# A change to a kernel

A Trainium2 kernel in raw Bass. Each change is traced through the code before it is run; then its result is given, and at the end why.

## The inputs

From the reference program:

~~~python
kernel_name = 'mk_seq_postln_d1_jaxref_r8_20e676'
_drawn_inputs = setup_inputs
def setup_inputs(seed: int=0):
    np.random.seed(seed)
    _w = jnp.asarray
    def _L0_attn_setup():
        import jax, jax.numpy as jnp
        import numpy as np
        N_HEAD = 32
        ROPE_BASE = 10000.0
        def _rope_cos_sin(T, n_elem, dtype):
            theta = 1.0 / ROPE_BASE ** (jnp.arange(0, n_elem, 2, dtype=dtype) / n_elem)
            seq_idx = jnp.arange(T, dtype=dtype)
            idx_theta = jnp.outer(seq_idx, theta)
            idx_theta2 = jnp.concatenate([idx_theta, idx_theta], axis=-1)
            return (jnp.cos(idx_theta2), jnp.sin(idx_theta2))
        def _apply_rope(x, cos, sin):
            d2 = x.shape[-1] // 2
            rot = jnp.concatenate([-x[..., d2:], x[..., :d2]], axis=-1)
            return x * cos + rot * sin
        key = jax.random.key(seed)
        k1, k2, k3, k4 = jax.random.split(key, 4)
        B, T, C = (1, 256, 512)
        s_in = 1.0 / np.sqrt(C)
        return {'x': jax.random.normal(k1, (B, T, C), jnp.float32), 'w_attn': jax.random.normal(k2, (3 * C, C), jnp.float32) * s_in, 'w_proj': jax.random.normal(k3, (C, C), jnp.float32) * s_in, 'adapter_wte': jax.random.normal(k4, (10, C), jnp.float32), 'gating': jnp.ones((1,), jnp.float32)}
    _L0_attn_in = _L0_attn_setup()
    def _L0_ffn_setup():
        import jax, jax.numpy as jnp
        import numpy as np
        TOP_K = 2
        SCALING = 32.0 / 64.0
        key = jax.random.key(seed)
        ks = jax.random.split(key, 6)
        Bsz, S, Din, Dout, R, E = (4, 256, 512, 512, 64, 16)
        x = jax.random.normal(ks[0], (Bsz, S, Din), dtype=jnp.float32)
        base_w = jax.random.normal(ks[1], (Dout, Din), dtype=jnp.float32) * 0.02
        base_b = jax.random.normal(ks[2], (Dout,), dtype=jnp.float32) * 0.02
        A = jax.random.normal(ks[3], (R, Din), dtype=jnp.float32) * (1.0 / np.sqrt(Din))
        B = jax.random.normal(ks[4], (E, Dout, R), dtype=jnp.float32) * 0.02
        router_w = jax.random.normal(ks[5], (E, Din), dtype=jnp.float32) * 0.02
        return {'x': x, 'base_w': base_w, 'base_b': base_b, 'A': A, 'B': B, 'router_w': router_w}
    _L0_ffn_in = _L0_ffn_setup()
    _d = {'L0_attn_x': _L0_attn_in['x'], 'L0_attn_w_attn': _L0_attn_in['w_attn'], 'L0_attn_w_proj': _L0_attn_in['w_proj'], 'L0_attn_adapter_wte': _L0_attn_in['adapter_wte'], 'L0_attn_gating': _L0_attn_in['gating'], 'L0_ffn_base_w': _L0_ffn_in['base_w'], 'L0_ffn_base_b': _L0_ffn_in['base_b'], 'L0_ffn_A': _L0_ffn_in['A'], 'L0_ffn_B': _L0_ffn_in['B'], 'L0_ffn_router_w': _L0_ffn_in['router_w']}
    _x0 = _d['L0_attn_x']
    _d['L0_attn_x'] = jax.random.normal(jax.random.fold_in(jax.random.key(seed), 1), (2, 1024, 512), dtype=_x0.dtype)
    del _x0
    return _d
def setup_inputs(seed=0):
    import zlib
    import numpy as np
    out = dict(_drawn_inputs(seed))
    spreads = {}
    factors = {'L0_ffn_base_b': 3.179}
    for name, (base, spread) in spreads.items():
        noise = np.random.default_rng([zlib.crc32(name.encode()), seed]).standard_normal(out[name].shape)
        drawn = base * np.exp(spread * noise) if base else spread * noise
        out[name] = jnp.asarray(drawn.astype(out[name].dtype))
    for name, factor in factors.items():
        out[name] = (out[name] * factor).astype(out[name].dtype)
    return out
~~~

## The kernel

This version passes the check below. Parts that the changes do not touch are left out, as marked.

~~~python
from contextlib import ExitStack
import concourse.bass as bass
from concourse import mybir
F32 = mybir.dt.float32
F32R = mybir.dt.float32r
I32 = mybir.dt.int32
ALU = mybir.AluOpType
ACT = mybir.ActivationFunctionType
AX = mybir.AxisListType
NB, T, C, H = 2, 1024, 512, 32
HD = C // H
J = 10
E, R = 16, 64
P = 128
CC = C // P
TT = 512
NTT = T // TT
BANK = 512
HG = 4
GB = H // HG
G = NB * GB
QT = T // P
PARTS = 2
TERMS = [(0, 0), (1, 0), (0, 1)]
KR = len(TERMS) * HD
KX = KR + 2
HALF = P // 2
NEG = -3.0e38
# ... lines 29 to 34 stand in the diff
MAX_BANKS = [
    [(0, 0, 1), (2, 0, 3)],
    [(1, 0, 2), (5, 4, 2)],
    [(3, 0, 4)],
    [(4, 0, 4)],
    [(4, 4, 1), (6, 4, 3)],
    [(5, 0, 4)],
    [(6, 0, 4)],
    [(7, 0, 4)],
    [(7, 4, 4)],
]
NMB = len(MAX_BANKS)
JOINED, EXCESS = 7, 8
BANK_ORDER = [[[2, 1, 0, 3, EXCESS, 5, JOINED, 4, 6], [2, 0, 6, 1, 5, 4, EXCESS, 3, JOINED]],
              [[2, 4, EXCESS, 3, 6, 0, 5, JOINED, 1], [3, 4, 6, 0, 5, EXCESS, 2, 1, JOINED]]]
EXCESS_FROM = 4
EXCESS_LAG = 1
NEGATE_AT = 22
NMX = HG * NMB
LEAD = 8
ROWS_LAG = 2
CHUNKS = G // 2
def width(hf, kb):
    return min(BANK, (hf + 1) * BANK - kb * P)
def whole(hf, kb):
    return [[(h, hf, kb, 0)] for h in range(HG)]
def joint(hf, kb, kb2):
    return [[(h, hf, kb, 0), (h, hf, kb2, width(hf, kb))] for h in range(HG)]
def halves(*blocks):
    return [[(h, hf, kb, 0), (h + 2, hf, kb, width(hf, kb))] for hf, kb in blocks for h in range(2)]
TILE_STEPS = [whole(0, 0), halves((0, 2), (1, 6)), joint(0, 1, 3), whole(1, 0), joint(1, 5, 7), whole(1, 1),
              whole(1, 4), whole(1, 2), whole(1, 3)]
NS = len(TILE_STEPS)
SCORE_BANKS = HG * NS
SCORE_BUFS, MAX_BUFS, PT_BUFS = 3, 4, 6
PLACE = {(hf, kb, h): (st, i, col) for st, chunks in enumerate(TILE_STEPS) for i, pieces in enumerate(chunks)
         for h, hf, kb, col in pieces}
assert all(sum(width(hf, kb) for _, hf, kb, _ in pieces) == BANK for chunks in TILE_STEPS for pieces in chunks)
VALUE_STEPS = [(0, [0]), (0, [2]), (0, [1, 3]), (1, [0]), (1, [6]), (1, [5, 7]), (1, [1]), (1, [4]), (1, [2]), (1, [3])]
NPV = len(VALUE_STEPS)
LAST_VALUE = [max(i for i, (hf, _) in enumerate(VALUE_STEPS) if hf == half_) for half_ in range(2)]
def tile_of(i):
    hf, kbs = VALUE_STEPS[i]
# ... lines 78 to 100 left out
assert all(a < b for a, b in zip(VALUES_AT, VALUES_AT[1:])) and VALUES_AT[-1] - SCORE_BANKS < VALUES_AT[0]
assert COPY_AT[0] < VALUES_AT[LAST_VALUE[0] + 1]
assert COPY_AT[1] - SCORE_BANKS < VALUES_AT[0] and COPY_AT[0] < SCORE_BANKS <= COPY_AT[1]
# ... lines 104 to 111 left out
def place_slots():
# ... lines 113 to 122 left out
    assert slot == SLOTS and tiles == NMX
# ... lines 124 to 141 left out
assert len(EXCESS_CHUNK) == HG and all(max_tile(n)[0] == 1 for n in EXCESS_CHUNK)
# ... lines 143 to 189 left out
def drive_tiles(eng, step):
    for j in range(4):
        step(j, j % 2)
    with eng.Fori(0, NTC // 2 - 3) as i:
        for k in range(2):
            step(2 * i + (4 + k), k)
    for j in range(NTC - 2, NTC + 2):
        step(j, j % 2)
def build(nc, d):
    with ExitStack() as ctx:
        def sem(name):
            return ctx.enter_context(nc.semaphore(name))
        def psum(name, cols, dt=F32):
            return ctx.enter_context(nc.psum_tensor(name, [P, cols], dt))
        def sb(stack, name, shape, dt=F32):
            return stack.enter_context(nc.sbuf_tensor(name, shape, dt))
        q_parts = nc.dram_tensor("q_parts", (NB * H, PARTS, HD, T), F32, kind="Internal").ap()
        dens = nc.dram_tensor("dens", (2, T // BANK, HG, BANK), F32, kind="Internal").ap()
        k_parts = nc.dram_tensor("k_parts", (NB * H, PARTS, HD, T), F32, kind="Internal").ap()
        ident = sb(ctx, "ident", [P, P])
        ones = sb(ctx, "ones", [4 * QT, P], F32R)
        cmask = sb(ctx, "cmask", [P, BANK])
        mx = [sb(ctx, f"mx{i}", [P, 2, HG, QT]) for i in range(3)]
        mall = sb(ctx, "mall", [P, HG * QT])
        mneg = sb(ctx, "mneg", [P, 2, 2, 2 * QT], F32R)
        mrow = [sb(ctx, f"mrow{i}", [2 * HG * QT, P], F32R) for i in range(3)]
        with ExitStack() as v:
            v_all = sb(v, "v_all", [P, G, QT, HG * HD])
        b_low = sb(ctx, "b_low", [P, 4, CC, C], F32R)
        y_all = sb(ctx, "y_all", [P, CC, NB * T])
        with ExitStack() as a:
            cs = sb(a, "cs", [P, 2, T])
            rope = [sb(a, f"rope{i}", [P, 2, TT]) for i in range(2)]
            rtmp = [sb(a, f"rtmp{i}", [P, TT]) for i in range(2)]
            xh, xl = [None, None], [None, None]
            for i in range(2):
                xh[i] = sb(a, f"xh{i}", [P, CC, TT], F32R)
                xl[i] = sb(a, f"xl{i}", [P, CC, TT], F32R)
            wqh = sb(a, "wqh", [P, CC, 2 * C], F32R)
            wql = sb(a, "wql", [P, CC, 2 * C], F32R)
            wvh = sb(a, "wvh", [P, CC, C], F32R)
            wvl = sb(a, "wvl", [P, CC, C], F32R)
            xs = sb(a, "xs", [P, 2, TT])
            part = [sb(a, f"part{i}", [P, PARTS, 2, TT], F32R) for i in range(2)]
            pat = [sb(a, f"pat{i}", [80, 4, P]) for i in range(2)]
            gate = sb(a, "gate", [P, 1])
            akm = sb(a, "akm", [P, 16])
            avm = sb(a, "avm", [80, 8])
            akbd = sb(a, "akbd", [P, 2, 2, 16, J])
            avbd = sb(a, "avbd", [80, 4, P])
            asum = sb(a, "asum", [P, 4, H])
            with ExitStack() as a0:
                at_raw = sb(a0, "at_raw", [P, CC, J])
                ath = sb(a0, "ath", [P, CC, 80], F32R)
                atl = sb(a0, "atl", [P, CC, 80], F32R)
            with ExitStack() as a1:
                asb = [sb(a1, f"asb{i}", [P, H, J]) for i in range(2)]
                pa = [sb(a1, f"pa{i}", [P, H, J]) for i in range(4)]
        bc = ctx.enter_context(ExitStack())
# ... lines 249 to 262 stand in the diff
            ks[i] = sb(bc, f"ks{i}", [P, 2, T], F32R)
        vb = [sb(bc, f"vb{i}", [P, QT, HG, VW]) for i in range(2)]
        yts = sb(bc, "yts", [P, T])
        yv = sb(bc, "yv", [P, T])
        rspread = sb(bc, "rspread", [P, T])
        den = sb(bc, "den", [P, T // 32])
        rden = sb(bc, "rden", [P, T // 32])
        nq = sb(bc, "nq", [P, 2, P], F32R)
        def rows_of(buf, i, dt=F32R):
            dims = "p a t" if len(buf.shape) == 3 else "p a b c"
            flat = buf[:].rearrange(f"{dims} -> p ({dims[2:]})")
            return (flat if flat.dtype == dt else flat.bitcast(dt))[:, i * C:(i + 1) * C]
        yth, ytl = ([rows_of(qs[2], 2 * n + i).rearrange("p (c n) -> p c n", c=CC) for i in range(2)] for n in range(2))
        gth_end, gtl_end = (qs[2][:, i].rearrange("p (c n) -> p c n", c=8) for i in range(2))
        def x_parts(t, m):
            return xth[m][:], xtl[m][:]
        def x_bank(t):
            return half(FF_BANK[1] if isinstance(t, int) and t == 0 else X_BANK)
        def router_bank(t):
            return half(PROJ_BANK if isinstance(t, int) and t == 0 else ROUTER_BANK)
        def g_halves(t):
            return [(0, CC), (CC, CC)] if isinstance(t, int) and t == NTC - 1 else [(0, 2 * CC)]
        def expanded(t):
            return (gth_end, gtl_end) if isinstance(t, int) and t == NTC - 1 else (gth[:], gtl[:])
        xin = [rows_of(vb[0], i, F32) for i in range(2)]
        ar_raw = cmask[:, 0:CC * (R + E)].rearrange("p (c n) -> p c n", c=CC)
        x1, xb = ([v_all[:].rearrange("p g q n -> p (g q n)")[:, (2 * n + i) * C:(2 * n + i + 1) * C] for i in range(2)] for n in range(2))
        wfh, wfl, wbh0 = (buf[:].rearrange("p r t -> p (r t)").rearrange("p (c n) -> p c n", c=CC)
                          for buf in (qs[1], ks[1], ks[2]))
        with ExitStack() as b:
            pt = [sb(b, f"pt{i}", [P, HG, BANK]) for i in range(PT_BUFS)]
        with ExitStack() as c:
            xth = [sb(c, f"xth{i}", [P, CC, P], F32R) for i in range(2)]
            xtl = [sb(c, f"xtl{i}", [P, CC, P], F32R) for i in range(2)]
            wbh1 = sb(c, "wbh1", [P, CC, C], F32R)
            gth, gtl = (sb(c, name, [P, 8, P], F32R) for name in ("gth", "gtl"))
            bias = sb(c, "bias", [P, C])
            gbuf = [sb(c, f"g{i}", [P, E, R]) for i in range(2)]
            outb = [sb(c, f"outb{i}", [P, C]) for i in range(2)]
        bank = [psum(f"bank{i}", 2 * 512) for i in range(4)]
        def half(i, dt=None):
            return bank[i // 2][:, 512 * (i % 2):512 * (i % 2) + 512]
        def max_out(use):
# ... lines 306 to 320 left out
        def S(name):
            if name not in s:
                s[name] = sem(name)
            return s[name]
# ... lines 325 to 358 left out
        def _(sp):
# ... lines 360 to 445 left out
            def move_y(g, i):
                r0, q0 = HALF * (g % 2), i * BANK
                sp.wait_ge(S("y_copied"), 2 * g + i + 1)
                if g >= 2:
                    sp.wait_ge(S("y_added"), HEAD["y_added"] + 2 * (g // 2 - 1) + i + 1)
                for h in range(HG):
                    sp.dma_start(yv[r0 + HD * h:r0 + HD * h + HD, q0:q0 + BANK], yts[VW * h:VW * h + HD, q0:q0 + BANK]
                                 ).then_inc(S(f"y{i}_moved"), 16)
            def spread_den(g):
                r0 = HALF * (g % 2)
                sp.wait_ge(S("den_inverted"), g + 1)
                if g >= 2:
                    sp.wait_ge(S("den_spread"), 16 * HG * (g - 1))
                sp.dma_start(dens[g % 2].rearrange("i h (a b) -> (i h a) b", b=T // 32), rden[:]).then_inc(S("den_stored"), 16)
                sp.wait_ge(S("den_stored"), 16 * (g + 1))
                for h in range(HG):
                    sp.dma_start(rspread[r0 + HD * h:r0 + HD * h + HD].rearrange("p (i c) -> p i c", c=BANK), dens[g % 2, :, h].partition_broadcast(HD)
                                 ).then_inc(S("den_spread"), 16)
            def sp_group(g):
                if g == G - 1:
                    sp.wait_ge(S("max_read"), reads_before(MAX_TOTAL))
                    sp.dma_start(ar_raw, d["arT"].rearrange("(c p) n -> p c n", p=P)).then_inc(S("ar_ld"), 16)
                    sp.wait_ge(S("pv_done"), (G - 1) * NPV)
                    load_xin(0, 0)
                    load_xin(1, 1)
                    sp.wait_ge(S("v_built"), G)
                    for n in (2, 3):
                        for c_ in range(CC):
                            load_weight(n, c_)
                if g + 2 < G:
                    load_group(g + 2, [0])
                if g > 0:
                    move_y(g - 1, 0)
                    move_den(g - 1, 1)
                    move_y(g - 1, 1)
                if g + 2 < G:
                    load_group(g + 2, [1])
                if g > 0:
                    spread_den(g - 1)
                move_den(g, 0)
                if g + 1 < G:
                    store_max(g + 1, use_of(g, ROWS_AT))
# ... lines 488 to 495 stand in the diff
                    sp.wait_ge(S("x1_built"), t - 1)
                sp.dma_start(xin[m], x_d[bass.ds(t * P, P), :]).then_inc(S(f"xin{m}"), 16)
            def store_out(t, m):
                sp.wait_ge(S("out_built"), t + 1)
                sp.dma_start(o_d[bass.ds(t * P, P), :], outb[m][:]).then_inc(S(f"ost{m}"), 16)
            for g in range(G):
                sp_group(g)
            sp.wait_ge(S("pv_done"), NPV * G)
            sp.dma_start(bias[:], d["base_b"].partition_broadcast(P)).then_inc(S("bias_ld"), 16)
            move_y(G - 1, 0)
            move_den(G - 1, 1)
            move_y(G - 1, 1)
            def sp_c(j, m):
                if isinstance(j, int) and j == 2:
                    spread_den(G - 1)
                if not isinstance(j, int) or 1 <= j < NTC - 1:
                    load_xin(j + 1, 1 - m)
                if not isinstance(j, int) or j >= 2:
                    store_out(j - 2, m)
            drive_tiles(sp, sp_c)
            for m in range(2):
                sp.wait_ge(S(f"ost{m}"), 16 * NTC // 2)
        @block.gpsimd
        def _(gp):
            gp.nop().then_inc(S("y_added"), HEAD["y_added"])
            gp.memset(ones[:].bitcast(F32), 1.0).then_inc(S("ones_set"), 1)
            gp.nop().then_inc(S("part_low"), HEAD["part_low"])
            def remainder(tau, j):
                gp.wait_ge(S("part_high"), 4 * tau + j + 1)
                gp.tensor_tensor(part[j % 2][:, 1], rope[j % 2][:], part[j % 2][:, 0], ALU.subtract).then_inc(S("part_low"), 1)
            def divide(k, i):
                g, n = 2 * k + 1, 2 * k + i
                q0 = i * BANK
                gp.wait_ge(S("den_spread"), 16 * HG * (g + 1))
                gp.wait_ge(S(f"y{i}_moved"), 16 * HG * (g + 1))
                gp.wait_ge(S("y_added"), HEAD["y_added"] + n)
                gp.tensor_tensor(yv[:, q0:q0 + BANK], yv[:, q0:q0 + BANK], rspread[:, q0:q0 + BANK], ALU.mult
                                 ).then_inc(S("y_divided"), 1)
                gp.wait_ge(S("y_divided"), n + 1)
                t0 = (k // CC) * T + q0
                ydst = y_all[:, k % CC, t0:t0 + BANK]
                gp.tensor_tensor(ydst, ydst, yv[:, q0:q0 + BANK], ALU.add).then_inc(S("y_added"), 1)
# ... lines 538 to 552 left out
            def split_y(t, m):
# ... lines 554 to 563 left out
                gp.tensor_tensor(ytl[m], src, yth[m], ALU.subtract).then_inc(S("y_low"), 1)
            def negate_q(g):
# ... lines 566 to 568 left out
                for par in range(2):
                    r0 = HALF * par
                    gp.tensor_scalar(nq[r0:r0 + KR], qs[slot_of(g + 1)][r0:r0 + KR, :, T - P:].bitcast(F32), -1.0, None, ALU.mult
# ... lines 572 to 578 left out
            def split_proj(c_):
# ... lines 580 to 582 left out
                gp.tensor_tensor(wpl[:, c_], wst[0][:, c_], wph[:, c_], ALU.subtract).then_inc(S("wp_low"), 1)
# ... lines 584 to 619 left out
            def add_bias(t, m):
# ... lines 621 to 625 left out
                gp.tensor_tensor(xb[m], x1[m], bias[:], ALU.add).then_inc(S("x1_biased"), 1)
            def expand(t, m):
                gp.wait_ge(S("combine"), t + 1)
# ... lines 629 to 631 left out
                gp.tensor_tensor(gbuf[m][:], comb[m][:].unsqueeze(2).to_broadcast([P, E, R]),
                                 hr[m][:].unsqueeze(1).to_broadcast([P, E, R]), ALU.mult).then_inc(S("g_built"), 1)
# ... lines 634 to 645 left out
        def _(act):
# ... lines 647 to 669 left out
            def exp_a(tau, a_):
                m = 4 * tau + a_
                act.wait_ge(S("adapter_shifted"), HEAD["adapter_shifted"] + m + 1)
                act.activation(asb[a_ % 2][:], asb[a_ % 2][:], ACT.Exp, scale=float(C) ** -0.5).then_inc(S("adapter_exp"), 1)
# ... lines 674 to 711 left out
                        to_pat(2, 0)
                        to_pat(3, 1)
                        to_chunks(4, y_out(0))
                        to_chunks(5, y_out(1))
                        first(tau, 2)
                        to_groups(6, v_out(2))
                        to_pat(7, 2)
                        to_pat(8, 3)
                        first(tau, 3)
                        to_groups(9, v_out(3))
                    else:
                        to_pat(4, 0)
                        to_pat(5, 1)
                        x_high(tau + 1, 1 - u, 1)
                        to_chunks(6, y_out(0))
                        to_chunks(7, y_out(1))
                        to_pat(8, 2)
                        to_pat(9, 3)
                        first(tau, 2)
                        first(tau, 3)
                    to_chunks(10, y_out(2))
                    to_chunks(11, y_out(3))
            act.wait_ge(S("part_high"), 4 * TILES)
            act.wait_ge(S("value_full"), NV * TILES)
            def evac_y(g, i):
                act.wait_ge(S("pv_done"), NPV * g + LAST_VALUE[i] + 1)
                if g > 0:
                    act.wait_ge(S(f"den{i}_moved"), 16 * g)
                    act.wait_ge(S(f"y{i}_moved"), 16 * HG * g)
                act.copy(yts[:, i * BANK:(i + 1) * BANK], values_out).then_inc(S("y_copied"), 1)
            def hi_x(t, m):
                act.wait_ge(S("x1_transposed"), t + 1)
                if isinstance(t, int) and t == 0:
                    act.wait_ge(S("pv_done"), (G - 1) * NPV + READ_UP[LAST_OF_PT[0]])
                act.copy(x_parts(t, m)[0].rearrange("p c n -> p (c n)"), x_bank(t)).then_inc(S("x1_high"), 1)
            def hi_g(t):
                act.wait_ge(S("g_transposed"), t + 1)
                if isinstance(t, int) and t == NTC - 1:
                    act.wait_ge(S("proj_full"), NTC)
                for c0, nc_ in g_halves(t):
                    act.copy(expanded(t)[0][:, c0:c0 + nc_].rearrange("p c n -> p (c n)"),
                             bank[0][:, c0 * P:(c0 + nc_) * P]).then_inc(S("g_high"), 1)
# ... lines 754 to 760 stand in the diff
                if i == 0:
                    act.wait_ge(S("v_built"), g + 1)
                    if slots_with(joined, g - 1):
                        act.wait_ge(S("max_read"), joins_read(g - 1))
                act.wait_ge(S("max_full"), use + 1)
                act.activation(excess_buf(g, EXCESS_HEADS[i]), max_out(use), ACT.Relu).then_inc(S("excess_copied"), 1)
            def act_group(g):
                for c in range(SCORE_BANKS):
                    st, h = divmod(c, HG)
                    n, k = g * SCORE_BANKS + c, NS * g + st
                    for i, slot in enumerate(slots_with(excess, g)):
                        if EXCESS_CHUNK[slot] == c:
                            copy_excess(g, i)
                    if c == copy_at(g)[0]:
                        evac_y(g, 0)
                    if c == COPY_AT[1] - SCORE_BANKS and g > 0:
                        evac_y(g - 1, 1)
                    if c == HG and g == 0:
                        for i in range(2):
                            act.wait_ge(S(f"pst{i}"), HEAD[f"pst{i}"] + 16 * 4 * TILES * 2)
                    if g == G - 1 and c == HIGH_X_AT:
                        hi_x(0, 0)
                    if g == G - 1 and c == ROUTER_EXP_AT:
                        router_exp(0, 0)
                    if h == 0 and k >= PT_BUFS:
                        act.wait_ge(S("pv_done"), NPV * ((k - PT_BUFS) // NS) + READ_UP[(k - PT_BUFS) % NS])
                    act.wait_ge(S("score_full"), n + 1)
                    act.activation(pt[k % PT_BUFS][:, h], score_out(g, c), ACT.Exp,
                                   scale=float(HD) ** -0.5).then_inc(S("exp_done"), 1)
            for g in range(G):
                act_group(g)
            evac_y(G - 1, 1)
            act.wait_ge(S("pv_done"), NPV * G)
            def act_c(j, m):
                sure = not isinstance(j, int)
                if not sure and j == 1:
                    hi_x(1, 1)
                if sure or 3 <= j <= NTC:
                    hi_x(j - 1, 1 - m)
                if not sure and j == 2:
                    hi_g(0)
                if sure or 3 <= j:
# ... lines 803 to 807 left out
        def _(ve):
# ... lines 809 to 813 left out
            def w_low(i):
                cs_, n0 = W_PIECES[i]
                ve.wait_ge(S("w_high"), i + 1)
                ve.tensor_tensor(W_PARTS[i][1], w_raw[:, cs_, n0:n0 + C], W_PARTS[i][0], ALU.subtract).then_inc(S("w_low"), 1)
            def x_low(tau, m, hf):
                ve.wait_ge(S("x_high"), HEAD["x_high"] + 2 * tau + hf + 1)
                ve.tensor_tensor(xl[m][:, 2 * hf:2 * hf + 2], xs[:],
                                 xh[m][:, 2 * hf:2 * hf + 2], ALU.subtract).then_inc(S("x_low"), 1)
            def x_low_first(c_):
# ... lines 823 to 826 left out
                ve.tensor_tensor(xl[0][:, c_], x_quarter(c_), xh[0][:, c_], ALU.subtract
# ... lines 828 to 833 left out
            ve.tensor_tensor(atl[:].rearrange("p c (h j) -> p c h j", j=J),
                             at_raw[:].unsqueeze(2).to_broadcast([P, CC, 8, J]),
                             ath[:].rearrange("p c (h j) -> p c h j", j=J), ALU.subtract).then_inc(S("adapter_low"), 1)
# ... lines 837 to 839 left out
            def spread_adapter():
# ... lines 841 to 843 left out
                ve.tensor_tensor(avbd[:].rearrange("p a (h e) -> p a h e", e=HD),
                                 half(7)[0:80].rearrange("p (a h e) -> p a h e", a=4, e=HD),
                                 avm[:].unsqueeze(1).unsqueeze(3).to_broadcast([80, 4, 8, HD]), ALU.mult
                                 ).then_inc(S("adapter_v_spread"), 1)
                ve.wait_ge(S("adapter_k_transposed"), 1)
                for hg in range(2):
                    for hf in range(2):
                        i = 2 * hg + hf
                        ve.tensor_tensor(akbd[:, hg, hf],
                                         akm[:].unsqueeze(2).to_broadcast([P, 16, J]),
                                         half(6)[:, 80 * i:80 * i + J].unsqueeze(1).to_broadcast([P, 16, J]),
                                         ALU.mult).then_inc(S("adapter_k_spread"), 1)
            def rotate(tau, u, j):
# ... lines 857 to 867 left out
                ve.tensor_tensor(ro[:, 0], a_, cos, ALU.mult).then_inc(S("unit_read"), 1)
                ve.tensor_tensor(rtmp[0][:], b_, sin, ALU.mult).then_inc(S("unit_read"), 1)
                ve.tensor_tensor(ro[:, 1], b_, cos, ALU.mult).then_inc(S("unit_read"), 1)
                ve.tensor_tensor(rtmp[1][:], a_, sin, ALU.mult).then_inc(S("unit_read"), 1)
                ve.wait_ge(S("unit_read"), HEAD["unit_read"] + 4 * (n + 1))
                ve.tensor_tensor(ro[:, 0], ro[:, 0], rtmp[0][:], ALU.subtract)
                ve.tensor_tensor(ro[:, 1], ro[:, 1], rtmp[1][:], ALU.add).then_inc(S("roped"), 1)
            def soft_shift(tau, a_):
# ... lines 876 to 879 left out
                ve.tensor_reduce(asum[:, 0], sc, AX.X, ALU.max).then_inc(S("adapter_step"), 1)
                ve.wait_ge(S("adapter_step"), n + 1)
                ve.tensor_tensor(asb[a_ % 2][:], sc, asum[:, 0].unsqueeze(2).to_broadcast([P, H, J]),
                                 ALU.subtract).then_inc(S("adapter_shifted"), 1)
            def soft_scale(tau, a_):
                m, n = 4 * tau + a_, SOFT_TILE * tau + soft_before(a_, 1)
                ve.wait_ge(S("adapter_exp"), m + 1)
                ve.tensor_reduce(asum[:, 1], asb[a_ % 2][:], AX.X, ALU.add).then_inc(S("adapter_step"), 1)
# ... lines 888 to 890 left out
                ve.tensor_scalar(asum[:, 3], asum[:, 2], gate[:, 0:1], None, ALU.mult).then_inc(S("adapter_step"), 1)
                ve.wait_ge(S("adapter_step"), n + 3)
                ve.tensor_tensor(pa[a_][:], asb[a_ % 2][:], asum[:, 3].unsqueeze(2).to_broadcast([P, H, J]),
                                 ALU.mult).then_inc(S("adapter_step"), 1)
            def max_bank(g, w, use):
# ... lines 896 to 899 left out
                if joined(g, w):
                    i = EXCESS_HEADS.index(h)
                    ve.wait_ge(S("excess_masked"), excess_before(g - 1) + i + 1)
                    ve.tensor_tensor_reduce(src, src, excess_buf(g - 1, h), 1.0, NEG, ALU.add, ALU.max,
# ... lines 904 to 906 left out
                for qt, k0, nk in pieces:
                    blk = src[:, col:col + nk * P]
                    if k0 + nk == qt + 1:
                        last = ve.tensor_tensor_reduce(blk, blk, cmask[:, BANK - nk * P:], 1.0, NEG, ALU.add, ALU.max,
                                                       mx[m][:, 0, h, qt:qt + 1])
                    else:
                        last = ve.tensor_reduce(mx[m][:, 1, h, qt:qt + 1], blk, AX.X, ALU.max)
                    col += nk * P
                last.then_inc(S("max_read"), 1)
            def max_rows(g, use):
# ... lines 917 to 919 left out
                ve.tensor_reduce(mall[:], mx[g % 3][:].rearrange("p s h q -> p (h q) s"), AX.X, ALU.max
# ... lines 921 to 923 left out
                ve.tensor_scalar(mneg[:, :, 0], rows, -1.0, None, ALU.mult).then_inc(S("max_neg_high"), 1)
                ve.wait_ge(S("max_neg_high"), g + 1)
                ve.scalar_tensor_tensor(out=mneg[:, :, 1], in0=rows, scalar=-1.0, in1=mneg[:, :, 0],
                                        op0=ALU.mult, op1=ALU.subtract).then_inc(S("max_negated"), 1)
# ... lines 928 to 994 left out
            def split(n):
# ... lines 996 to 998 left out
                ve.tensor_tensor(WEIGHTS[n][1], wst[n], WEIGHTS[n][0], ALU.subtract).then_inc(S("cweight_low"), 1)
            def lo_x(t, m):
                ve.wait_ge(S("x1_high"), t + 1)
                high, low = (part_.rearrange("p c n -> p (c n)") for part_ in x_parts(t, m))
                ve.tensor_tensor(low, x_bank(t), high, ALU.subtract).then_inc(S("x1_low"), 1)
            def lo_g(t):
                for i, (c0, nc_) in enumerate(g_halves(t)):
                    ve.wait_ge(S("g_high"), t + 1 + i)
                    high, low = (part_[:, c0:c0 + nc_].rearrange("p c n -> p (c n)") for part_ in expanded(t))
                    ve.tensor_tensor(low, bank[0][:, c0 * P:(c0 + nc_) * P], high, ALU.subtract).then_inc(S("g_low"), 1)
            def add_residual(t, m):
                ve.wait_ge(S("proj_full"), t + 1)
                ve.wait_ge(S(f"xin{m}"), 16 * ((t >> 1) + 1) if not isinstance(t, int) else 16 * (t // 2 + 1))
                ve.tensor_tensor(xin[m], xin[m], half(PROJ_BANK), ALU.add).then_inc(S("attn_summed"), 1)
            def add_ff(t, m):
                ve.wait_ge(S("ff_full"), t + 1)
                ve.wait_ge(S("x1_biased"), t + 1)
                ve.tensor_tensor(xb[m], xb[m], half(FF_BANK[m]), ALU.add).then_inc(S("ff_summed"), 1)
            def norms(j, m):
# ... lines 1018 to 1024 left out
                    ve.wait_ge(S("ff_summed"), j - 2)
                    work.append((1, xb[1 - m], outb[1 - m][:], "out_built"))
                k = [NORM_STEPS * j]
                def link(ins, alone=False):
                    ins.then_inc(S("norm_step"), 1)
                    k[0] = k[0] + 1
                    ve.wait_ge(S("norm_step"), k[0])
                    if not isinstance(k[0], int) and alone:
                        ve.sem_inc(S("carrier"), 1)
                c0, c1 = work[0][0], work[-1][0] + 1
                v, y, u = (sm[:, o + c0:o + c1] for o in (32, 34, 36))
                for c_, src, _, _ in work:
                    last = ve.bn_stats(sm[:, 16 + 6 * c_:22 + 6 * c_], src)
                link(last, alone=True)
                for c_, _, _, _ in work:
                    last = ve.bn_aggr(sm[:, 28 + 2 * c_:30 + 2 * c_], sm[:, 16 + 6 * c_:22 + 6 * c_])
                link(last)
                var = sm[:, 28:32].rearrange("p (c s) -> p c s", s=2)[:, c0:c1, 1:2].rearrange("p c s -> p (c s)")
                link(ve.tensor_scalar(v, var, EPS, None, ALU.add))
                link(ve.tensor_scalar(y.bitcast(I32), v.bitcast(I32), -0.5, float(0x5F3759DF), ALU.mult, ALU.add))
                if not sure and j == NTC + 2:
                    link(ve.tensor_scalar(sm[:, 38:39], v, -0.5, None, ALU.mult))
                    for _ in range(NEWTON):
                        link(ve.scalar_tensor_tensor(out=u, in0=y, scalar=sm[:, 38:39], in1=y, op0=ALU.mult, op1=ALU.mult))
                        link(ve.scalar_tensor_tensor(out=y, in0=u, scalar=1.5, in1=y, op0=ALU.add, op1=ALU.mult))
                for _ in range(NEWTON if sure or j < NTC + 2 else 0):
                    link(ve.tensor_tensor(u, y, y, ALU.mult))
                    link(ve.scalar_tensor_tensor(out=u, in0=u, scalar=-0.5, in1=v, op0=ALU.mult, op1=ALU.mult))
                    link(ve.scalar_tensor_tensor(out=y, in0=u, scalar=1.5, in1=y, op0=ALU.add, op1=ALU.mult))
                for c_, src, out, done in work:
                    if done == "x1_built":
                        if ahead(j - 1):
                            ve.wait_ge(S("x1_biased"), j - 1)
                        if ahead(j - 1):
                            ve.wait_ge(S("x1_transposed"), j - 1)
                    elif sure or j >= 5:
                        ve.wait_ge(S(f"ost{1 - m}"), 16 * ((j - 3) >> 1))
                    ve.tensor_scalar(out, src, sm[:, 28 + 2 * c_:29 + 2 * c_], sm[:, 34 + c_:35 + c_],
                                     ALU.subtract, ALU.mult).then_inc(S(done), 1)
            def route(t, m):
                o = 2 * m
                ve.wait_ge(S("router_full"), t + 1)
# ... lines 1067 to 1073 stand in the diff
                    step[0] = step[0] + 1
                def sync():
                    ve.wait_ge(S("route_step"), step[0])
                sync()
# ... lines 1078 to 1107 stand in the diff
                link(ve.reciprocal(sm[:, 68:69], sm[:, 67:68]))
# ... lines 1109 to 1122 stand in the diff
            split(2)
            lo_x(0, 0)
            norms(1, 1)
            route(0, 0)
# ... lines 1127 to 1133 stand in the diff
                    lo_g(j - 2)
                if sure or j >= 3:
                    add_ff(j - 3, 1 - m)
                if not sure and j == 1:
                    lo_x(1, 1)
                if sure or 3 <= j <= NTC:
                    lo_x(j - 1, 1 - m)
                if not sure and j == 2:
                    norms(2, 0)
                    lo_g(0)
                if sure or 3 <= j <= NTC:
                    lo_g(j - 2)
                if sure or 2 <= j <= NTC:
                    route(j - 1, 1 - m)
                if not sure and j == 1:
                    invert(G - 1)
                if sure or j >= 3:
                    norms(j, m)
            drive_tiles(ve, ve_c)
            add_ff(NTC - 1, (NTC - 1) % 2)
            norms(NTC + 2, (NTC + 2) % 2)
        @block.tensor
        def _(pe):
            pe.nop().then_inc(S("unit_full"), HEAD["unit_full"])
            pe.wait_ge(S("mask_cleared"), 1)
            for _ in range(WARM_UP):
                pe.matmul(half(7)[:, 0:BANK - P], cmask[:, 0:P], cmask[:, 0:BANK - P], start=True, stop=True)
            def adapter():
                pe.wait_ge(S("adapter_low"), 1)
                for i, (piece, bk) in enumerate(((W_K, 6), (W_V, 7))):
                    pe.wait_ge(S("w_low"), piece + 1)
                    high, low = W_PARTS[piece]
                    for c_ in range(CC):
                        last = three(pe, half(bk)[0:80], ath[:, c_], atl[:, c_], high[:, c_], low[:, c_], c_ == 0, c_ == CC - 1)
                    last.then_inc(S(("adapter_k_full", "adapter_v_full")[i]), 1)
            def adapter_transposes():
                pe.wait_ge(S("c_ld"), 16 * 4)
                pe.wait_ge(S("adapter_k_copied"), 1)
                for i in range(4):
                    last = pe.transpose(half(6)[:, 80 * i:80 * i + 80], pat[0][:, i], ident[0:80, 0:80])
                last.then_inc(S("adapter_k_transposed"), 1)
            def unit_half(tau, m, j, hf):
# ... lines 1176 to 1457 left out
            def ar(t, m, parts=range(CC)):
# ... lines 1459 to 1469 left out
                for c_ in parts:
                    last = three(pe, router_bank(t)[:, 0:R + E], high[:, c_], low[:, c_], arh[:, c_], arl[:, c_],
# ... lines 1472 to 1509 left out
                for c_ in range(CC):
                    three(pe, half(FF_BANK[m]), high[:, c_], low[:, c_], wfh[:, c_], wfl[:, c_], c_ == 0, False)
            def delta(t, m):
                pe.wait_ge(S("g_low"), t + 1)
                pe.wait_ge(S("cweight_low"), 3)
                high, low = expanded(t)
                for c_ in range(8):
                    if isinstance(t, int) and t == NTC - 2 and c_ == LAST_EXPANDED:
                        t_g(t + 1, 1 - m)
                    if isinstance(t, int) and t == NTC - 1 and c_ == CC:
                        pe.wait_ge(S("g_low"), t + 2)
                    wbh, wbl = ((wbh0, wbl0), (wbh1, wbl1))[c_ // CC]
                    last = three(pe, half(FF_BANK[m]), high[:, c_], low[:, c_], wbh[:, c_ % CC], wbl[:, c_ % CC], False, c_ == 7)
                last.then_inc(S("ff_full"), 1)
            def pe_c(j, m):
                sure = not isinstance(j, int)
                if sure or 3 <= j <= NTC:
                    t_x(j - 1, 1 - m)
                if sure or 3 <= j <= NTC:
                    t_g(j - 2, m)
                if not sure and j == 2:
                    t_g(0, m)
                if not sure and j == NTC - 1:
                    proj(j, m)
                if sure or 2 <= j <= NTC:
                    ar(j - 1, 1 - m)
                if sure or 3 <= j < NTC - 1:
                    proj(j, m)
                if sure or 1 <= j <= NTC:
                    base(j - 1, 1 - m)
                if sure or j >= 2:
                    delta(j - 2, m)
            drive_tiles(pe, pe_c)
def constants():
    import numpy as np
    theta = np.float32(1.0) / np.power(np.float32(10000.0), (np.arange(0, HD, 2, dtype=np.float32) / np.float32(HD)))
    angle = np.outer(np.arange(T, dtype=np.float32), theta.astype(np.float32)).astype(np.float32)
    cs = np.stack([np.cos(angle.astype(np.float64)), np.sin(angle.astype(np.float64))]).astype(np.float32)
    p = np.arange(P)
    a = np.arange(8 * J)
    return {
        "cos_sin": np.ascontiguousarray(cs[:, :, p % 8].transpose(2, 0, 1)),
        "ident": np.eye(P, dtype=np.float32),
# ... lines 1553 to 1559 stand in the diff
    import numpy as np
    import concourse.bacc as bacc
    from concourse.bass_utils import run_bass_kernel_spmd
    x = np.asarray(L0_attn_x).reshape(NB * T, C)
    w = np.asarray(L0_attn_w_attn)
    qk = w[:2 * C].reshape(2, 2, 16, 2, 8, C).transpose(0, 1, 3, 2, 4, 5).reshape(2 * C, C)
    arrays = {
        "x": x,
        "xT": x.T,
        "w_attnT": np.concatenate([qk, w[2 * C:]]).T,
        "w_projT": np.asarray(L0_attn_w_proj).T,
        "adapterT": np.asarray(L0_attn_adapter_wte).T,
        "gating": np.asarray(L0_attn_gating),
        "base_wT": np.asarray(L0_ffn_base_w).T,
        "base_b": np.asarray(L0_ffn_base_b),
        "arT": np.concatenate([np.asarray(L0_ffn_A), np.asarray(L0_ffn_router_w)]).T,
        "B_T": np.asarray(L0_ffn_B).transpose(0, 2, 1).reshape(E * R, C),
    }
    arrays.update(constants())
    arrays = {k: np.ascontiguousarray(v) for k, v in arrays.items()}
    nc = bacc.Bacc("TRN2", target_bir_lowering=False, num_devices=1)
    d = {k: nc.dram_tensor("in_" + k, v.shape, mybir.dt.from_np(v.dtype), kind="ExternalInput").ap() for k, v in arrays.items()}
    d["out"] = nc.dram_tensor("out", (NB * T, C), F32, kind="ExternalOutput").ap()
    build(nc, d)
    r = run_bass_kernel_spmd(nc, [{"in_" + k: v for k, v in arrays.items()}], core_ids=[0])
    return r.results[0]["out"].reshape(NB, T, C)
~~~

## The check

Each version is built for the chip and then run in the instruction-level simulator with its race detector on. The run must end, and the outputs must be finite and agree with the reference within bounds. A version can fail by a data race, a semaphore race, a deadlock, NaN or inf, wrong values, a read of memory that it has not written, or a refusal by the build. The simulator fills memory that was never written with NaN and refuses most reads of bytes that still belong to an earlier tile. The race detector takes semaphore waits and drains, with what follows from them, as order. Queue order serves between TensorE's matmuls and transposes, except in the row-tile case below; on another engine it does not order a compute instruction's write after an earlier compute instruction's read, whatever the distance. It also counts as data races, when nothing orders them, two engines on one PSUM bank and 32-partition quadrant, reads included; two matmuls from different row tiles of one tiling mode into one bank and quadrant; and two Pool instructions in which different Q7 cores both read or both write the same 16 partitions, the cores being counted from each operand's start partition. A wait on an engine's compute instruction covers its earlier compute instructions. Most reads of SBUF or PSUM bytes last written under another tensor's name are refused, padding included.

## Change 1, to the kernel above

~~~diff
--- before.py
+++ after.py
@@ -29,6 +29,10 @@
 VW = 32
 EPS = 1e-5
 NEWTON = 3
+TOP = 2
+PADS = 8 - TOP
+PAD = 4.0
+ROUTE_STEPS = 7
 NORM_STEPS = 4 + 3 * NEWTON
 HEAD = {"y_added": 2, "unit_full": 4, "unit_read": 8, "roped": 2, "part_low": 2,
         "value_read": 2, "adapter_shifted": 2, "x_high": 2, "x_low": 2, "pst0": 16, "pst1": 16}
@@ -249,14 +253,14 @@
         wph = sb(bc, "wph", [P, CC, C], F32R)
         wpl = sb(bc, "wpl", [P, CC, C], F32R)
         arh = sb(bc, "arh", [P, CC, R + E], F32R)
-        rev = sb(bc, "rev", [P, E])
         hr = [sb(bc, f"hr{i}", [P, R]) for i in range(2)]
-        ex = [sb(bc, f"ex{i}", [P, E]) for i in range(2)]
+        ex = [sb(bc, f"ex{i}", [P, E + PADS]) for i in range(2)]
         sm = sb(bc, "sm", [P, 72])
-        rt = sb(bc, "rt", [P, 6, E])
+        rest = sb(bc, "rest", [P, E + PADS])
+        chosen = sb(bc, "chosen", [P, E])
         comb = [sb(bc, f"comb{i}", [P, E]) for i in range(2)]
         arl = sb(bc, "arl", [P, CC, R + E], F32R)
-        sb(bc, "spare", [P, 688 - 2 * R - 4 * E - 72 - 6 * E - CC * (R + E)])
+        sb(bc, "spare", [P, 704 - 2 * R - 6 * E - 3 * PADS - 72 - CC * (R + E)])
         qs, ks = [None] * 3, [None] * 3
         for i in range(3):
             qs[i] = sb(bc, f"qs{i}", [P, 2, T], F32R)
@@ -488,8 +492,6 @@
                 for n, c_ in WEIGHTS_AT.get(g, []):
                     sp.wait_ge(S("max_read"), joins_read(g - 1))
                     load_weight(n, c_)
-                if g == G - 2:
-                    sp.dma_start(rev[:], d["rev"]).then_inc(S("rev_ld"), 16)
             x_d, o_d = d["x"], d["out"]
             def load_xin(t, m):
                 if ahead(t - 1):
@@ -754,7 +756,7 @@
             def router_exp(t, m):
                 act.wait_ge(S("router_neg_max"), t + 1)
                 act.copy(hr[m][:], router_bank(t)[:, 0:R]).then_inc(S("hidden"), 1)
-                act.activation(ex[m][:], router_bank(t)[:, R:R + E], ACT.Exp, bias=sm[:, 8 + 2 * m:9 + 2 * m], scale=1.0,
+                act.activation(ex[m][:, 0:E], router_bank(t)[:, R:R + E], ACT.Exp, bias=sm[:, 8 + 2 * m:9 + 2 * m], scale=1.0,
                                accum_out=sm[:, 9 + 2 * m:10 + 2 * m]).then_inc(S("router_exp"), 1)
             def copy_excess(g, i):
                 use = use_of(g, slots_with(excess, g)[i])
@@ -1067,7 +1069,7 @@
                 apart(ve, t + 1)
                 top = sm[:, 48:56]
                 ve.max(top, router_bank(t)[:, R:R + E]).then_inc(S("route_step"), 1)
-                k = 13 * t
+                k = ROUTE_STEPS * t
                 step = [k + 1]
                 def link(ins):
                     ins.then_inc(S("route_step"), 1)
@@ -1078,30 +1080,13 @@
                 ve.tensor_scalar(sm[:, 8 + o:9 + o], top[:, 0:1], -1.0, None, ALU.mult).then_inc(S("router_neg_max"), 1)
                 ve.wait_ge(S("router_exp"), t + 1)
                 apart(ve, t + 1)
-                e_ = ex[m][:]
-                big = sm[:, 56:64]
-                link(ve.max(big, e_))
+                e_, big = ex[m][:, 0:E], sm[:, 56:64]
+                link(ve.max(big, ex[m][:]))
                 sync()
-                link(ve.scalar_tensor_tensor(out=rt[:, 0], in0=e_, scalar=big[:, 0:1], in1=rev[:],
-                                             op0=ALU.is_equal, op1=ALU.mult))
+                link(ve.match_replace(rest[:], big, ex[m][:], 0.0))
+                link(ve.tensor_tensor(sm[:, 66:67], big[:, PADS:PADS + 1], big[:, PADS + 1:PADS + 2], ALU.add))
                 sync()
-                link(ve.tensor_reduce(sm[:, 64:65], rt[:, 0], AX.X, ALU.max))
-                sync()
-                link(ve.tensor_scalar(rt[:, 1], rt[:, 0], sm[:, 64:65], None, ALU.is_equal))
-                sync()
-                link(ve.scalar_tensor_tensor(out=rt[:, 2], in0=rt[:, 1], scalar=-2.0, in1=e_, op0=ALU.mult, op1=ALU.add))
-                sync()
-                link(ve.scalar_tensor_tensor(out=rt[:, 3], in0=rt[:, 2], scalar=big[:, 1:2], in1=rev[:],
-                                             op0=ALU.is_equal, op1=ALU.mult))
-                sync()
-                link(ve.tensor_reduce(sm[:, 65:66], rt[:, 3], AX.X, ALU.max))
-                sync()
-                link(ve.scalar_tensor_tensor(out=rt[:, 4], in0=rt[:, 3], scalar=sm[:, 65:66], in1=rt[:, 1],
-                                             op0=ALU.is_equal, op1=ALU.add))
-                sync()
-                link(ve.tensor_tensor(rt[:, 5], rt[:, 4], e_, ALU.mult))
-                link(ve.tensor_tensor(sm[:, 66:67], big[:, 0:1], big[:, 1:2], ALU.add))
-                sync()
+                link(ve.tensor_tensor(chosen[:], e_, rest[:, 0:E], ALU.subtract))
                 link(ve.scalar_tensor_tensor(out=sm[:, 67:68], in0=sm[:, 9 + o:10 + o], scalar=1e-6, in1=sm[:, 66:67],
                                              op0=ALU.mult, op1=ALU.add))
                 sync()
@@ -1109,14 +1094,17 @@
                 sync()
                 if ahead(t - 1):
                     ve.wait_ge(S("g_built"), t - 1)
-                ve.tensor_scalar(comb[m][:], rt[:, 5], sm[:, 68:69], 0.5, ALU.mult, ALU.mult).then_inc(S("combine"), 1)
+                ve.tensor_scalar(comb[m][:], chosen[:], sm[:, 68:69], 0.5, ALU.mult, ALU.mult).then_inc(S("combine"), 1)
                 if isinstance(t, int):
-                    assert step[0] == 13 * (t + 1)
+                    assert step[0] == ROUTE_STEPS * (t + 1)
             ve.wait_ge(S("score_full"), (G - 1) * SCORE_BANKS)
             split(1)
             norms(0, 0)
             ve.wait_ge(S("ar_ld"), 16)
             ve.tensor_copy(arh[:], ar_raw).then_inc(S("ar_high"), 1)
+            for i in range(2):
+                ve.memset(ex[i][:, E:E + PADS], PAD).then_inc(S("padded"), 1)
+            ve.wait_ge(S("padded"), 2)
             ve.wait_ge(S("ar_high"), 1)
             ve.tensor_tensor(arl[:], ar_raw, arh[:], ALU.subtract).then_inc(S("ar_low"), 1)
             invert(G - 2)
@@ -1127,7 +1115,6 @@
             ve.wait_ge(S("pv_done"), (G - 1) * NPV + READ_UP[LAST_OF_PT[1]])
             split(3)
             ve.wait_ge(S("pv_done"), G * NPV)
-            ve.wait_ge(S("rev_ld"), 16)
             def ve_c(j, m):
                 sure = not isinstance(j, int)
                 if not sure and j == NTC + 1:
@@ -1553,7 +1540,6 @@
         "akm": (p[:, None] // 8 == np.arange(16)).astype(np.float32),
         "avm": (a[:, None] // J == np.arange(8)).astype(np.float32),
         "cmask": np.where(p[None, :] <= p[:, None], 0.0, NEG).astype(np.float32),
-        "rev": np.ascontiguousarray(np.broadcast_to(np.arange(E, 0, -1, dtype=np.float32), (P, E))),
     }
 def kernel(L0_attn_x, L0_attn_w_attn, L0_attn_w_proj, L0_attn_adapter_wte, L0_attn_gating, L0_ffn_base_w,
            L0_ffn_base_b, L0_ffn_A, L0_ffn_B, L0_ffn_router_w):
~~~

### Trace

1. The hunks in order.
- Constants: TOP=2, PADS=6, PAD=4.0, ROUTE_STEPS=7.
- SBUF: `rev` and `rt` go, `ex[i]` grows from 16 to 22 columns, `rest` [P,22] and `chosen` [P,16] arrive, and `spare` is resized.
- SP: the `rev` load with its semaphore `rev_ld` goes.
- ScalarE: the exponent is written to `ex[m][:, 0:E]`.
- VectorE `route`: the step base becomes 7*t, and the tie-breaking chain becomes max, match_replace, add, subtract. `comb` reads `chosen`.
- VectorE, before the C phase: two memsets of columns 16..21 count on the new semaphore `padded`, with a wait for 2.
- VectorE: the `rev_ld` wait goes, and so does the host constant `rev`.

2. Does the layout move anything behind it? Before, in words from `rev` on: 16+128+32+72+96+32+320, with spare 688-128-64-72-96-320 = 8, in all 704. After: 128+44+72+22+16+32+320 = 634, with spare 704-128-96-18-72-320 = 70, in all 704. The spare stays positive, and `qs[0]` keeps its offset in `bc`: 8192+8192+1280+2816 = 20480 bytes if tensors are packed without rounding.

3. What if the allocator rounds each size up to 32 bytes? Then 88 becomes 96 for `ex0`, `ex1` and `rest`, and 280 becomes 288, a shift of 32 bytes. Total in bytes: the outer tensors take 512+512+2048+768+128+256+1536 = 5760, plus 32768 for `b_low` and 32768 for `y_all`, so 71296. `bc` takes 20480+49152+8192+12288+256+1024 = 91392, and `pt` 49152. The sum is 211840 of about 212,800, so 32 more bytes still fit.

4. A shift would matter in another way. In `a`, `cs`, `rope` and `rtmp` take 8192+8192+4096 = 20480 bytes, so `qs[0]` starts exactly at `xh[0]`. Shifted, `ks[0]` could reach into `xh[1]`. The first loads' waits are in omitted lines, and no printed line shows any rounding. This stays a residual risk, not a finding.

5. Who last used the bytes of `ex` before the new memset? The range lies from about 16384+1280+512 = 18176 in `bc`, which is `rtmp[0]` (16384..18431). `rtmp` is written and read by VectorE in `rotate`. The memset comes after `ve.wait_ge(S("score_full"), (G - 1) * SCORE_BANKS)`. Those scores hang on q and k parts, themselves made from roped results through `roped`, `part_high` and the stores. `arh`, just before `ex`, is written by VectorE in the same place. The old reads are thus behind a wait.

6. Are the pads written before their first read? `ve.memset(ex[i][:, E:E + PADS], PAD).then_inc(S("padded"), 1)` runs twice, then `ve.wait_ge(S("padded"), 2)`. Only then comes `route(0, 0)`, whose `ve.max(big, ex[m][:])` reads all 22 columns under the name `ex`. For t=1 the buffer is `ex[1]`, also set. ScalarE writes only 0..15, so the pads survive all 16 tiles. The memset and the ACTIVATE touch disjoint bytes.

7. Is the selection right? The exponent uses a bias of minus the top logit, so values lie in (0, 1] and the largest is about 1. The table's error is some hundred ULP, far below 4.0. The eight maxima are six times 4.0, then the two largest: `big[:, 6:7]` and `big[:, 7:8]`, which are PADS and PADS+1. Their sum goes to `sm[:, 66:67]`.

8. match_replace puts 0.0 into `rest` where the eight values match in `ex`. The six copies of 4.0 fall on columns 16..21, which nothing reads later. The top two of 0..15 become 0. `chosen = e_ - rest` gives e-0 = e there and e-e = 0 exactly elsewhere, the same as the old mask times e_. A tie across rank two matters only with equal exponents; one match per listed value gives the first occurrence, as the old descending `rev` did. The normaliser `sm[:, 67:68]` and the factor 0.5 are unchanged.

9. Operand rules: `rest`, `big` and `ex` are fp32 in SBUF, 22, 8 and 22 columns wide. The Trainium skill's VectorE page lists MATCH_VALUE_LOAD with MATCH_REPLACE_8 as two instructions of one input each, so no two-input quadrant trouble arises. All tensors start at partition 0.

10. Step count for t=0: max top 1, max big 2, match_replace 3, add 4, subtract 5, scalar_tensor_tensor 6, reciprocal 7. That equals ROUTE_STEPS. For t=1 the base is 7 and the end 14; in the loop `7*t` is an expression as `13*t` was; t=15 ends at 112. The assert `step[0] == ROUTE_STEPS * (t + 1)` holds.

11. The Trainium skill's VectorE page warns that its DRAIN makes no same-engine read-after-write safe, so each read needs a wait. `big` is written at step 2, and `sync()` waits for 2 before match_replace and the add. `rest` and `sm[:, 66:67]` are written at 3 and 4, and `sync()` waits for 4 before the subtract and the normaliser. `sm[:, 67:68]` and `chosen` are at 6 and 5, and `sync()` waits for 6 before the reciprocal. The wait for 7 comes before `comb`. Neither unsynced pair depends within itself.

12. Writes after reads: `rest` at t+1 follows the wait for 7 of t, which covers the subtract at step 5. `chosen` is read last by the `comb` instruction, which counts on `combine`. At t+1 `ve.max(top, ...)` increments `route_step` and `sync()` waits for it, which covers the earlier `comb`. `big` is rewritten after the same wait.

13. `ex[m]` at t+2 is written by ScalarE after `router_neg_max >= t+3`. VectorE issues that increment after waits that cover its reads at steps 2, 3 and 5 of tile t. That leaves no open overwrite.

14. Removed waits: `rev_ld`, together with its readers and its DMA. The old intermediate syncs guarded only `rt` values. `apart(ve, t + 1)` keeps its places around the router bank; its body is omitted, but no PSUM access was added, since all new instructions work in SBUF.

15. Weighing: no printed line yields a fault. The riskiest new access is the full-width read of `ex` with its pads, closed by `ve.wait_ge(S("padded"), 2)`, with the unseen size rounding of the allocator as the remaining doubt. The forecast is that the version passes.

Verdict before the run: it passes the check (chance of passing: 86 in 100).

### Result

The version failed with a data race.

~~~text
RaceCondition: Single-core race (core 0)
WRITE(ks1) without proper synchronization with prior op READ(wqh) which is PE instruction #421, but this WRITE is only synchronized with PE instructions through #410. The current op is SDMA packets on HWDGE queue of SP (qSPDynamicHW) engines 0,1,2,3,4,5,6,7,8,9,10,11,12,13,14,15 (#54 on engine 0).
Prior Instruction I-6664 :  PE Matmult out=[dt.float32@bank0_set:[[1024, 128], [1, 512]]] in=[dt.float32r@xl0_set:[[2048, 128], [1, 512]], dt.float32r@wqh_set:[[4096, 128], [1, 128]]] start_tensor_calc=False stop_tensor_calc=False tile_size=(128, 128) tile_position=(0, 0) 
Current Instruction I-125 :  SP DMACopy out=[dt.float32@ks1_set:[[2048, 16], [1024, 2], [1, 1024]]] in=[dt.float32@k_parts_set:[[1024, 16], [65536, 2], [1, 1024]]] queue=qSPDynamicHW mode=Copy oob_is_err=True cce_op=AluOpType.bypass single_packet=False ant_dge_precooked=True  update:S[qk_early]+=16
~~~

## Trying a fix

Steps 3 and 4 weighed a 32-byte shift but set it aside. The message confirms it: SP's DMA write of `ks1` meets PE #421's read of `wqh`, while PE is covered only through #410. In `a`, `wqh` starts at 20480 + 4 * 8192 = 53248. In `bc`, `qs0`, `ks0`, `qs1`, `ks1` follow 20480 bytes, so `ks1` should end exactly there. The message fits sizes rounded to 32 bytes: both `ex` and `rest` grow from 88 to 96, and `spare` from 280 to 288, pushing `ks1` 32 bytes into `wqh`. The changed `spare` line counts 22 columns per padded buffer. It must count 24, leaving 704-128-96-24-72-320 = 64 words. A new SP wait would delay the load and leave every later offset wrong. No other changed size is off a 32-byte multiple.

~~~diff
--- before.py
+++ after.py
@@ -261,5 +261,5 @@
         comb = [sb(bc, f"comb{i}", [P, E]) for i in range(2)]
         arl = sb(bc, "arl", [P, CC, R + E], F32R)
-        sb(bc, "spare", [P, 704 - 2 * R - 6 * E - 3 * PADS - 72 - CC * (R + E)])
+        sb(bc, "spare", [P, 704 - 2 * R - 6 * E - 3 * 8 - 72 - CC * (R + E)])
         qs, ks = [None] * 3, [None] * 3
         for i in range(3):
~~~

With 64 words `spare` takes 256 bytes and needs no rounding, so the block totals 2816 bytes again and `qs0` returns to 20480. `ks1` then ends at 53248, clear of `wqh`, and the space total returns to its old value. What remains is a second fault in the new routing chain or in the pads over `rtmp0`, hidden so far by the early stop; the printed waits speak against it. Chance of passing: 88 in 100.

The patched version passed the check.

The run confirms the layout cause: restoring the boundary alone removes the race, and no second fault appears. It does not settle the granule, since rounding to 16 bytes shifts as much as 32. The patch cures the overlap without a new wait and gives up none of the change, but `3 * 8` still relies on the allocator padding `ex` and `rest`. The patched version was not run on a chip.

## Why change 1 failed

The message states the rule that decides: a write needs order after a prior read of its bytes. Before the change, separate bytes protected the load, since `ks[1]` ended where `wqh` began.

A chip can be harmed too (not run). The Trainium skill's DMA page says that DMA engines do not wait on semaphores; any wait happens on the issuing sequencer before dispatch. By the message the load is ordered after PE only through #410, so K data may replace projection weights before PE reads them; the waits of that load stand in left-out lines.

The trace in hindsight. Step 4 went wrong. Step 3 computed the right 32-byte shift and a correct capacity sum, but used the shift for nothing else. Step 4's remark that a shifted `ks[0]` could reach into `xh[1]` is correct. It then set the question aside with "no printed line shows any rounding", and did not carry the layout on to `ks[1]` and `wqh`.

What the printed code offered was a pattern. Every tensor of the old block was a multiple of 32 bytes: `rev` 64, `hr` 256, `ex` 64, `sm` 288, `rt` 384, `comb` 64, `arl` 1280, spare 32. The `spare` tensor's size is computed so that the block always sums to 704 words. The change brought in the first sizes off that pattern, 88 and 280. Its formula counts words alone, so it holds the boundary only if nothing is rounded; the patched version counts the padded sizes instead.

Step 2 proved the sum under that assumption, and step 15 then ranked the pads above it. The routing count and the space sum stand. Step 14 was loose, without bearing on the failure: the removed syncs also guarded `sm[:, 64:65]` and `sm[:, 65:66]`, whose writers and readers went with them.

To carry over. When a resize leans on a filler tensor to keep later buffers at fixed addresses, check each new size in bytes against the allocator's likely rounding. Then follow any shift to every tensor of another scope that a buffer newly overlaps, and look for a wait that orders the two.
